# Decoder layer with gated segment attention, cross-attention and top-2 experts

A Trainium2 kernel in raw Bass, and a series of changes to it. Each change is traced through the code, then its result is given.

The kernel runs three phases, each written as one instruction stream per engine, with semaphores as the order between the engines. The attention phase walks sixteen heads over two half batches: Sync loads weights, Scalar and Pool split them into high and low parts, Tensor projects and multiplies, and Vector, with Scalar's Exp, does the softmax and the gating. The cross phase walks eight batches in two 64-row halves, with `q_sel` and `k_sel` holding the selected queries and keys that `scores` multiplies. The expert phase routes each token to two experts, scatters rows to DRAM by indirect DMA, runs tiles of 128 rows through two slots, and gathers the results back. Waits carry running counts such as `2 * b + ch + 1`, so each wait names the increment that makes a buffer full or free.

## The inputs

The reference program's inputs, by name, type and shape:

~~~text
x: float32 [8, 128, 256]
ctx_512: float32 [8, 128, 64]
L0_attn_Wq: float32 [256, 2048]
L0_attn_Wk: float32 [256, 2048]
L0_attn_Wv: float32 [256, 2048]
L0_attn_Wo: float32 [2048, 256]
L0_attn_betas: float32 [1, 16, 1, 128]
L0_xattn_Wq: float32 [256, 256]
L0_xattn_Wkv_expand: float32 [512, 64]
L0_xattn_Wout: float32 [256, 256]
L0_ffn_gate_kernel: float32 [256, 8]
L0_ffn_w0_kernel: float32 [8, 256, 512]
L0_ffn_w1_kernel: float32 [8, 256, 512]
L0_ffn_wo_kernel: float32 [8, 512, 256]
~~~

## The kernel

This version passes the check below. Parts that the changes do not touch are left out, as marked.

~~~python
from contextlib import ExitStack
import concourse.bass as bass
from concourse import mybir
F32 = mybir.dt.float32
F32R = mybir.dt.float32r
BF16 = mybir.dt.bfloat16
I32 = mybir.dt.int32
U32 = mybir.dt.uint32
ALU = mybir.AluOpType
ACT = mybir.ActivationFunctionType
AX = mybir.AxisListType
P = 128
BANK = 512
B, S, D = 8, 128, 256
KD = D // P
H, DK, SEG = 16, 128, 64
HB = 4
HALVES = B // HB
TOK = HB * S
GH = 4
NG = H // GH
NH, NGRP = HALVES * H, HALVES * NG
LN_EPS = 1e-5
MASKED = -3.0e38
ATT_SCALE = 1.0 / float(DK) ** 0.5
class Core:
    def __init__(self, nc, ctx):
        self.nc, self.ctx = nc, ctx
        self.psum = ctx.enter_context(nc.psum_tensor("psum", [P, 8 * BANK], F32))
# ... lines 30 to 34 left out
    def sb(self, name, shape, dt, ctx=None):
        return (ctx or self.ctx).enter_context(self.nc.sbuf_tensor(name, shape, dt))
    def sem(self, name):
        return self.ctx.enter_context(self.nc.semaphore(name))
# ... lines 39 to 46 left out
    def at(self, half, h):
        return not self.looped and self.half == half and self.h == h
# ... lines 49 to 56 left out
def attention_phase(c, x, betas, wqk, wv, wo, beta_dram):
    nc = c.nc
    phase = ExitStack()
    def sb(name, shape, dt):
        return c.sb(name, shape, dt, phase)
# ... lines 62 to 125 left out
    with nc.Block() as block:
        @block.sync
        def _(sp):
            xv = x.rearrange("b s d -> s b d")
            def load_qk(h, slot):
                sp.dma_start(qk_raw[:, slot, :], wqk[bass.ds(h, 1)].rearrange("a p n -> (a p) n")).then_inc(qk_loaded[slot], 16)
            def load_wv(g):
                sp.dma_start(wv_raw[:, :, :], wv[bass.ds(g, 1)].rearrange("a p (k n) -> (a p) k n", k=KD)).then_inc(wv_loaded, 16)
            sp.dma_start(c.x_sb[:, 0:HB, :], xv[:, 0:HB, :]).then_inc(x_loaded[0], 16)
            sp.dma_start(c.x_sb[:, HB:B, :], xv[:, HB:B, :]).then_inc(x_loaded[1], 16)
            load_qk(0, 0)
            load_wv(0)
            load_qk(1, 1)
            sp.dma_start(wo_sb[:, :, :], wo.rearrange("h v n -> v h n")).then_inc(wo_loaded, 16)
            def step(s):
                if s.half < HALVES - 1 or s.looped or s.h < H - 2:
                    ahead = s.h + 2 if s.looped else (s.h + 2) % H
                    sp.wait_ge(qk_lo_ready, s.n + 1)
                    load_qk(ahead, s.j % 2)
                if s.j == 1 and not s.at(HALVES - 1, H - 3):
                    sp.wait_ge(wv_lo_ready, s.group + 1)
                    load_wv(s.group - s.half * NG + 1 if s.looped else (s.group + 1) % NG)
            head_steps(sp, step)
        @block.gpsimd
        def _(pool):
            pool.dma_start(gate_in[:, :], betas.rearrange("a h b v -> (a h b) v")).then_inc(gate_loaded, 16)
            pool.memset(c.ident[:, :], 0.0).then_inc(ident_zeroed, 1)
            pool.memset(c.ident_b[:, :], 0.0).then_inc(ident_zeroed, 1)
            pool.memset(mask[:, :, :], 0.0).then_inc(ident_zeroed, 1)
            pool.memset(c.eps[:, :], LN_EPS).then_inc(consts_ready, 1)
            pool.wait_ge(ident_zeroed, 3)
            for m in (c.ident, c.ident_b):
                pool.affine_select(out=m[:, :], in_=m[:, :], compare_op=ALU.not_equal, fill=1.0, base=0,
                                   pattern=[[-1, P]], channel_multiplier=1).then_inc(consts_ready, 1)
            for seg in range(2):
                pool.wait_ge(consts_ready, 3 + seg)
                rows = mask[seg * SEG:(seg + 1) * SEG, :, :]
                pool.affine_select(out=rows, in_=rows, compare_op=ALU.is_ge, fill=MASKED, base=0,
                                   pattern=[[0, HB], [-1, SEG]], channel_multiplier=1).then_inc(consts_ready, 1)
            pool.wait_ge(consts_ready, 5)
            pool.wait_ge(gate_made, 2)
            pool.dma_start(beta_dram.rearrange("a h v -> h a v"), gate[:, :, :]).then_inc(gate_stored, 16)
            pool.wait_ge(gate_stored, 16)
            beta_rows = beta_dram.rearrange("a h v -> a (h v)")
            pool.dma_start(gate_x[0:SEG, :], beta_rows[0:1, :].to_broadcast([SEG, H * DK])).then_inc(gate_spread, 16)
            pool.dma_start(gate_x[SEG:P, :], beta_rows[1:2, :].to_broadcast([SEG, H * DK])).then_inc(gate_spread, 16)
            pool.dma_start(gate_y[:, :], beta_rows[1:2, :].to_broadcast([P, H * DK])).then_inc(gate_spread, 16)
            def split_qk(n, slot):
                pool.wait_ge(qk_hi_ready, n + 1)
                pool.tensor_tensor(qk_lo[:, slot, :], qk_raw[:, slot, :], qk_hi[:, slot, :], ALU.subtract).then_inc(qk_lo_ready, 1)
            def split_wv(group):
                pool.wait_ge(wv_hi_ready, group + 1)
                pool.tensor_tensor(wv_lo[:, :, :], wv_raw[:, :, :], wv_hi[:, :, :], ALU.subtract).then_inc(wv_lo_ready, 1)
            split_qk(0, 0)
            split_wv(0)
            split_qk(1, 1)
            def step(s):
                if s.half < HALVES - 1 or s.looped or s.h < H - 2:
                    split_qk(s.n + 2, s.j % 2)
                if s.j == 2 and not s.at(HALVES - 1, H - 2):
                    split_wv(s.group + 1)
            head_steps(pool, step)
        @block.scalar
        def _(act):
            act.wait_ge(gate_loaded, 16)
            act.activation(gate_exp[:, 0, :], gate_in[:, :], ACT.Exp, scale=-1.0).then_inc(gate_exped, 1)
            act.activation(gate_exp[:, 1, :], gate_in[:, :], ACT.Exp).then_inc(gate_exped, 1)
            act.wait_ge(var_ready, 1)
            act.wait_ge(consts_ready, 1)
            act.activation(std[:, :], meanvar[:, :, 1], ACT.Sqrt, bias=c.eps[:, :]).then_inc(std_ready, 1)
            def split_qk(n, pair, slot):
                act.wait_ge(qk_loaded[slot], pair * 16 + 16)
                act.activation(qk_hi[:, slot, :], qk_raw[:, slot, :], ACT.Copy).then_inc(qk_hi_ready, 1)
            def split_wv(group):
                act.wait_ge(wv_loaded, group * 16 + 16)
                act.activation(wv_hi[:, :, :], wv_raw[:, :, :], ACT.Copy).then_inc(wv_hi_ready, 1)
            def evacuate_qk(n):
                act.wait_ge(proj_done, n * 2 + 1)
                act.activation(qk[:, 0:TOK], q_ps[:, :], ACT.Copy).then_inc(qk_ready, 1)
                act.wait_ge(proj_done, n * 2 + 2)
                act.activation(qk[:, TOK + SEG:2 * TOK + SEG], k_ps[:, :], ACT.Copy).then_inc(qk_ready, 1)
                act.wait_ge(qk_ready, n * 2 + 2)
                act.activation(relu_neg[:, :, :, :], linear_in, ACT.Relu, scale=-1.0).then_inc(relu_ready, 1)
                act.wait_ge(relu_ready, n + 1)
                act.activation(exp_neg[:, :, :, :], relu_neg[:, :, :, :], ACT.Exp, scale=-1.0).then_inc(expneg_ready, 1)
            def transposed_x(half):
                for k in range(KD):
                    act.wait_ge(xt_done, half * KD + k + 1)
                    act.activation(xt_hi[:, k, half * TOK:(half + 1) * TOK], c.bank[4 + k][:, :], ACT.Copy).then_inc(xt_hi_ready, 1)
            split_qk(0, 0, 0)
            split_wv(0)
            transposed_x(0)
            split_qk(1, 0, 1)
            evacuate_qk(0)
            transposed_x(1)
            def step(s):
                act.wait_ge(shifted_ready, s.n + 1)
                act.activation(probs[:, :, :], shifted[:, :, :], ACT.Exp, scale=ATT_SCALE).then_inc(probs_ready, 1)
                if not s.at(HALVES - 1, H - 1):
                    evacuate_qk(s.n + 1)
                act.wait_ge(t_done, s.n + 1)
                act.activation(weights_t[:, :, :], t_ps, ACT.Copy).then_inc(wt_ready, 1)
                act.wait_ge(att_done, s.n + 1)
                if s.at(1, 0):
                    act.wait_ge(out_done, HB)
                act.activation(att[:, :, :, bass.ds(s.h, 1), :].rearrange("p c g h q -> p (h g) q c"),
                               att_ps.rearrange("p b (g q c) -> p (b g) q c", g=2, c=H), ACT.Copy).then_inc(att_ready, 1)
                if s.half < HALVES - 1 or s.looped or s.h < H - 2:
                    split_qk(s.n + 2, s.pair + 1, s.j % 2)
                if s.j == 2 and not s.at(HALVES - 1, H - 2):
                    act.wait_ge(v_done, s.group * HB + HB)
                    split_wv(s.group + 1)
            head_steps(act, step)
        @block.vector
        def _(dve):
            dve.memset(sigma[:, :, :, :], 1.0 / DK).then_inc(fills_ready, 1)
            dve.memset(sums[:, :, :], 1.0).then_inc(fills_ready, 1)
            dve.memset(weights[:, :, :, :], 0.0).then_inc(fills_ready, 1)
            dve.wait_ge(gate_exped, 2)
            dve.tensor_scalar(gate_exp[:, :, :], gate_exp[:, :, :], 1.0, None, ALU.add).then_inc(gate_made, 1)
            dve.wait_ge(gate_made, 1)
            dve.reciprocal(gate[:, :, :], gate_exp[:, :, :]).then_inc(gate_made, 1)
# ... lines 248 to 258 left out
            def normalise(half):
                for b in range(half * HB, (half + 1) * HB):
                    dve.tensor_scalar(xn[:, b, :], c.x_sb[:, b, :], meanvar[:, b, 0:1], rstd[:, b:b + 1],
                                      ALU.subtract, ALU.mult).then_inc(xn_ready, 1)
            def transposed_x(half):
                for k in range(KD):
# ... lines 265 to 268 left out
            def sigma_of(n):
                dve.wait_ge(expneg_ready, n + 1)
                dve.scalar_tensor_tensor(out=sigma[:, :, :, 0:SEG], in0=linear_in, scalar=1.0, in1=exp_neg[:, :, :, :],
                                         op0=ALU.add, op1=ALU.max).then_inc(sigma_ready, 1)
            def scaled_values(group, cols):
                for b in range(HB):
                    v_ps = c.bank[b % 2]
                    dve.wait_ge(v_done, group * HB + b + 1)
                    dve.tensor_tensor(v_x[:, b, :], v_ps[:, :], gate_x[:, cols], ALU.mult)
                    dve.tensor_tensor(v_y[:, b, :], v_ps[:, :], gate_y[:, cols], ALU.mult).then_inc(v_ready, 1)
            normalise(0)
            normalise(1)
# ... lines 281 to 285 left out
            def step(s):
                dve.wait_ge(soft_done, s.n + 1)
                dve.tensor_reduce(row_max[:, :], soft_ps, AX.X, ALU.max).then_inc(max_ready, 1)
                dve.wait_ge(max_ready, s.n + 1)
                dve.tensor_tensor(shifted[:, :, :], soft_ps, row_max[:, :].unsqueeze(2).to_broadcast([P, HB, SEG]),
                                  ALU.subtract).then_inc(shifted_ready, 1)
                dve.wait_ge(lin_done, s.n + 1)
                dve.tensor_reduce(sums[SEG:P, 1, :], lin_ps[SEG:P, :, :], AX.X, ALU.add)
                dve.wait_ge(probs_ready, s.n + 1)
                dve.tensor_reduce(sums[:, 0, :], probs[:, :, :], AX.X, ALU.add).then_inc(sums_ready, 1)
                dve.wait_ge(sums_ready, s.n + 1)
                dve.reciprocal(inv[:, :, :], sums[:, :, :]).then_inc(inv_ready, 1)
                dve.wait_ge(inv_ready, s.n + 1)
                if not s.at(0, 0):
                    dve.wait_ge(t_done, s.n)
                for seg in range(2):
                    rows = slice(seg * SEG, (seg + 1) * SEG)
                    dve.tensor_tensor(weights[rows, :, seg, :], probs[rows, :, :],
                                      inv[rows, 0, :].unsqueeze(2).to_broadcast([SEG, HB, SEG]), ALU.mult)
                dve.tensor_tensor(weights[SEG:P, :, 0, :], lin_ps[SEG:P, :, 0:SEG],
                                  inv[SEG:P, 1, :].unsqueeze(2).to_broadcast([SEG, HB, SEG]), ALU.mult).then_inc(weights_ready, 1)
                if s.at(1, 0):
                    add_output(0)
                if not s.at(HALVES - 1, H - 1):
                    sigma_of(s.n + 1)
                if s.j == GH - 1 and not s.at(HALVES - 1, H - 1):
                    first = s.group - s.half * NG + 1 if s.looped else (s.group + 1) % NG
                    scaled_values(s.group + 1, bass.ds(first * (GH * DK), GH * DK))
            def add_output(half):
                for b in range(HB):
                    dve.wait_ge(out_done, half * HB + b + 1)
                    rows = c.x_sb[:, half * HB + b, :]
                    dve.tensor_tensor(rows, rows, o_ps[b % 2][:, 0:D], ALU.add).then_inc(x_added, 1)
            head_steps(dve, step)
            add_output(HALVES - 1)
        @block.tensor
        def _(pe):
# ... lines 323 to 346 left out
            def project_values(n, half, group):
                pe.wait_ge(wv_lo_ready, group + 1)
                pe.wait_ge(qk_ready, n * 2 + 2)
                for b in range(HB):
# ... lines 351 to 353 left out
                    split_product(c.bank[b % 2][:, :], (xt_hi, xt_lo), (wv_hi, wv_lo),
                                  lambda t, k: t[:, k, at:at + S], lambda w, k: w[:, k, :]).then_inc(v_done, 1)
            def soft_scores(n):
                pe.wait_ge(qk_ready, n * 2 + 2)
# ... lines 358 to 365 left out
            def linear_scores(n):
                pe.wait_ge(sigma_ready, n + 1)
                for b in range(HB):
                    last = pe.matmul(lin_ps[SEG:P, b, :], sigma[:, 0, b, 0:SEG], sigma[:, 1, b, :], start=True, stop=True)
                last.then_inc(lin_done, 1)
# ... lines 371 to 389 left out
            def step(s):
                if s.j == 0:
                    pe.wait_ge(v_ready, s.group * HB + HB)
                if not s.at(HALVES - 1, H - 1):
                    next_half = s.half + 1 if s.at(s.half, H - 1) else s.half
                    if s.at(0, H - 1):
                        pe.wait_ge(xt_lo_ready, HALVES * KD)
                    project(s.n + 1, next_half, (s.j + 1) % 2, True)
                pe.wait_ge(weights_ready, s.n + 1)
                for b in range(HB):
                    last = pe.transpose(t_ps[:, b, :], weights[:, b, :, :].rearrange("p g t -> p (g t)"), c.ident[:, :])
                last.then_inc(t_done, 1)
                if not s.at(HALVES - 1, H - 1):
                    soft_scores(s.n + 1)
                pe.wait_ge(wt_ready, s.n + 1)
                if not s.at(0, 0):
                    pe.wait_ge(att_ready, s.n)
                cols = slice(s.j * DK, (s.j + 1) * DK)
                for b in range(HB):
                    pe.matmul(att_ps[:, b, 0:SEG], v_y[:, b, cols], weights_t[:, b, 0:SEG], start=True, stop=True)
                    last = pe.matmul(att_ps[:, b, SEG:S], v_x[:, b, cols], weights_t[:, b, SEG:S], start=True, stop=True)
                last.then_inc(att_done, 1)
                if not s.at(HALVES - 1, H - 1):
                    linear_scores(s.n + 1)
                    if s.j == GH - 1:
                        project_values(s.n + 1, next_half, s.group + 1)
                if s.at(s.half, H - 1):
                    output(s.half)
            head_steps(pe, step)
    phase.close()
NX, HD, L = 16, 16, 64
CROSS_SCALE = 1.0 / float(HD) ** 0.5
CH = NX // 2
ROWG = 32
def cross_phase(c, ctx_t, wq_t, wkv_t, wout_t):
    nc = c.nc
    phase = ExitStack()
    def sb(name, shape, dt):
        return c.sb(name, shape, dt, phase)
# ... lines 429 to 460 left out
    ln_chain, var_ready, std_ready, xn_ready = sem("x_ln_chain"), sem("x_var_ready"), sem("x_std_ready"), sem("x_xn_ready")
    kv_done, kv_ready = sem("x_kv_done"), sem("x_kv_ready")
    xt_done, xt_ready = sem("x_xt_done"), sem("x_xt_ready")
    q_done, q_ready, sel_ready = sem("x_q_done"), sem("x_q_ready"), sem("x_sel_ready")
    s_done, max_ready, shifted_ready = sem("x_s_done"), sem("x_max_ready"), sem("x_shifted_ready")
    probs_ready, t_done, t_ready = sem("x_probs_ready"), sem("x_t_done"), sem("x_t_ready")
    pv_done, inv_ready, heads_ready = sem("x_pv_done"), sem("x_inv_ready"), sem("x_heads_ready")
    ht_done, ht_ready, y_done, y_added = sem("x_ht_done"), sem("x_ht_ready"), sem("x_y_done"), sem("x_y_added")
    def chunk_heads(ch):
        return [(r * 4 + k * 2 + odd, 2 * ch + r, k, odd) for r in range(2) for k in range(KD) for odd in range(2)]
    def batches(eng, step):
        step(0, 0)
        with eng.Fori(1, B - 1) as b:
            step(b, None)
        step(B - 1, B - 1)
    with nc.Block() as block:
        @block.sync
        def _(sp):
            sp.dma_start(ctx_in[:, :, :], ctx_t.rearrange("b l s -> l b s")).then_inc(w_loaded, 16)
            sp.dma_start(wkv[:, :], wkv_t).then_inc(w_loaded, 16)
            sp.dma_start(wq[:, :, :], wq_t.rearrange("(k p) n -> p k n", p=P)).then_inc(w_loaded, 16)
            sp.dma_start(wout[:, :, :], wout_t.rearrange("(k p) n -> p k n", p=P)).then_inc(w_loaded, 16)
            c.load_experts(sp, zero_rows)
        @block.gpsimd
        def _(pool):
            pool.memset(zero_rows[:, :], 0.0).then_inc(c.zeros_made, 1)
            pool.wait_ge(c.zeros_made, 1)
            pool.memset(mask[:, :, :], 0.0).then_inc(consts, 1)
            pool.memset(v_aug[:, :, :, HD:HD + 1], 1.0).then_inc(consts, 1)
            pool.memset(parity[:, :], 0.0).then_inc(consts, 1)
            pool.wait_ge(consts, 3)
            pool.affine_select(out=mask[:, :, :], in_=mask[:, :, :], compare_op=ALU.is_ge, fill=MASKED, base=0,
                               pattern=[[0, 4], [-1, S]], channel_multiplier=1).then_inc(consts, 1)
            n = 4
            for odd in range(2):
                col = parity[:, odd:odd + 1]
                for start in range(HD * odd, P, 2 * HD):
                    for base, fill in ((start, 1.0), (start + HD, 0.0)):
                        if base < P:
                            pool.wait_ge(consts, n)
                            pool.affine_select(out=col, in_=col, compare_op=ALU.is_gt, fill=fill, base=base,
                                               pattern=[[0, 1]], channel_multiplier=-1).then_inc(consts, 1)
                            n += 1
            c.n_x_consts = n
            pool.wait_ge(consts, n)
        @block.scalar
        def _(act):
            for i in range(4):
                act.wait_ge(kv_done, i + 1)
                act.activation(k_t[:, i // 2, (i % 2) * BANK:(i % 2 + 1) * BANK], c.bank[i][:, :], ACT.Copy).then_inc(kv_ready, 1)
            for i in range(4):
                act.wait_ge(kv_done, 5 + i)
                act.activation(v_aug[:, 2 * i:2 * i + 2, :, 0:HD], c.bank[4 + i][:, :].rearrange("p (b h d) -> p b h d", b=2, h=NX),
                               ACT.Copy).then_inc(kv_ready, 1)
            act.wait_ge(var_ready, 1)
            act.activation(std[:, :], meanvar[:, :, 1], ACT.Sqrt, bias=c.eps[:, :]).then_inc(std_ready, 1)
            for i in range(4):
                act.wait_ge(q_done, i + 1)
                act.activation(q_t[:, i // 2, (i % 2) * BANK:(i % 2 + 1) * BANK], c.bank[4 + i][:, :], ACT.Copy).then_inc(q_ready, 1)
            def step(b, static):
                for ch in range(2):
                    u = 2 * b + ch
                    act.wait_ge(shifted_ready, u + 1)
                    if not static == 0:
                        act.wait_ge(t_done, u - 1)
                    act.activation(probs[:, ch, :, :], shifted[:, :, :], ACT.Exp, scale=CROSS_SCALE).then_inc(probs_ready, 1)
                    act.wait_ge(t_done, u + 1)
                    if not static == 0:
                        act.wait_ge(pv_done, u - 1)
                    act.activation(probs_t[:, ch, :, :], t_ps, ACT.Copy).then_inc(t_ready, 1)
                    if ch == 0 and static != 0:
                        head_columns(b - 1)
            def head_columns(b):
                act.wait_ge(ht_done, b + 1)
                act.activation(heads_t[:, :, :], ht_ps.rearrange("p (k s) -> p k s", k=KD), ACT.Copy).then_inc(ht_ready, 1)
            batches(act, step)
            head_columns(B - 1)
        @block.vector
        def _(dve):
            for b in range(B):
                dve.bn_stats(stats[:, b, :], c.x_sb[:, b, :]).then_inc(ln_chain, 1)
            for b in range(B):
                dve.wait_ge(ln_chain, b + 1)
                last = dve.bn_aggr(meanvar[:, b, :], stats[:, b, :])
            last.then_inc(var_ready, 1)
            dve.wait_ge(std_ready, 1)
            dve.reciprocal(rstd[:, :], std[:, :]).then_inc(ln_chain, 1)
            dve.wait_ge(ln_chain, B + 1)
            for b in range(B):
                dve.tensor_scalar(xn[:, b, :], c.x_sb[:, b, :], meanvar[:, b, 0:1], rstd[:, b:b + 1],
                                  ALU.subtract, ALU.mult).then_inc(xn_ready, 1)
            for i in range(4):
                dve.wait_ge(xt_done, i + 1)
                dve.tensor_copy(xn_t[:, i % 2, (i // 2) * BANK:(i // 2 + 1) * BANK], c.bank[i][:, :]).then_inc(xt_ready, 1)
            def select(b, ch):
                rows = slice(2 * ch * ROWG, 2 * (ch + 1) * ROWG)
                at = bass.ds(b * S, S)
                for odd in range(2):
                    dve.tensor_scalar(q_sel[rows, odd, :, :], q_t[rows, :, at], parity[rows, odd:odd + 1], None, ALU.mult)
                dve.tensor_copy(k_sel[rows, :, :], k_t[rows, :, at]).then_inc(sel_ready, 1)
            dve.wait_ge(q_ready, 4)
            dve.wait_ge(kv_ready, 4)
            dve.wait_ge(consts, c.n_x_consts)
            select(0, 0)
            select(0, 1)
            def step(b, static):
                for ch in range(2):
                    u = 2 * b + ch
                    dve.wait_ge(s_done, u + 1)
                    dve.tensor_reduce(row_max[:, ch, :], s_ps[ch], AX.X, ALU.max).then_inc(max_ready, 1)
                    dve.wait_ge(max_ready, u + 1)
                    if not (static == 0 and ch == 0):
                        dve.wait_ge(probs_ready, u)
                    dve.tensor_tensor(shifted[:, :, :], s_ps[ch], row_max[:, ch, :].unsqueeze(2).to_broadcast([P, CH, S]),
                                      ALU.subtract).then_inc(shifted_ready, 1)
                    if static != B - 1:
                        select(b + 1, ch)
                    if ch == 0 and static != 0:
                        normalise(b - 1)
                    if ch == 1 and static != 0:
                        add_output(b - 1)
            def normalise(b):
                dve.wait_ge(pv_done, 2 * b + 2)
                dve.reciprocal(inv[:, :], o_ps[:, :, HD]).then_inc(inv_ready, 1)
                dve.wait_ge(inv_ready, b + 1)
                dve.wait_ge(ht_done, b)
                dve.tensor_tensor(heads[:, :, :], o_ps[:, :, 0:HD], inv[:, :].unsqueeze(2).to_broadcast([P, NX, HD]),
                                  ALU.mult).then_inc(heads_ready, 1)
            def add_output(b):
                dve.wait_ge(y_done, b + 1)
                rows = c.x_sb[:, bass.ds(b, 1), :].rearrange("p b d -> p (b d)")
                dve.tensor_tensor(rows, rows, y_ps, ALU.add).then_inc(y_added, 1)
            batches(dve, step)
            normalise(B - 1)
            add_output(B - 1)
        @block.tensor
        def _(pe):
            pe.wait_ge(w_loaded, 64)
# ... lines 599 to 601 left out
            for i in range(4):
# ... lines 603 to 605 left out
                last.then_inc(kv_done, 1)
            pe.wait_ge(kv_ready, 4)
            for i in range(4):
                half, k = i // 2, i % 2
# ... lines 610 to 612 left out
                last.then_inc(xt_done, 1)
            pe.wait_ge(kv_ready, 8)
            pe.wait_ge(xt_ready, 4)
            for i in range(4):
                for k in range(KD):
                    last = pe.matmul(c.bank[4 + i][:, :], wq[:, k, (i // 2) * P:(i // 2 + 1) * P],
                                     xn_t[:, k, (i % 2) * BANK:(i % 2 + 1) * BANK], start=k == 0, stop=k == KD - 1)
                last.then_inc(q_done, 1)
            pe.wait_ge(q_ready, 4)
            pe.wait_ge(consts, c.n_x_consts)
            def scores(b, ch, first):
                if not first:
                    pe.wait_ge(shifted_ready, 2 * b + ch - 1)
                pe.wait_ge(sel_ready, 2 * b + ch + 1)
                for r in range(2):
                    pe.matmul(c.bank[2 * ch + r][:, :], c.ident_b[:, :], mask[:, :, :], start=True, stop=False,
                              skip_group_check=True)
                for place, group, k, odd in chunk_heads(ch):
                    rows = slice(group * ROWG, (group + 1) * ROWG)
                    last = pe.matmul(s_ps[ch][:, place, :], q_sel[rows, odd, k, :], k_sel[rows, k, :],
                                     start=False, stop=True, skip_group_check=True)
                last.then_inc(s_done, 1)
            def weigh(b, ch):
                pe.wait_ge(t_ready, 2 * b + ch + 1)
                if ch == 0:
                    pe.wait_ge(heads_ready, b)
# ... lines 639 to 642 left out
                last.then_inc(pv_done, 1)
            def transpose_weights(b, ch, first):
                pe.wait_ge(probs_ready, 2 * b + ch + 1)
                if not first:
                    pe.wait_ge(t_ready, 2 * b + ch)
                for place in range(CH):
                    last = pe.transpose(t_ps[:, place, :], probs[:, ch, place, :], c.ident[:, :])
                last.then_inc(t_done, 1)
            def transpose_heads(b):
                pe.wait_ge(heads_ready, b + 1)
                pe.wait_ge(y_added, b)
                for k in range(KD):
                    last = pe.transpose(ht_ps[:, k * S:(k + 1) * S], heads[:, k * CH:(k + 1) * CH, :].rearrange("p h d -> p (h d)"),
                                        c.ident[:, :])
                last.then_inc(ht_done, 1)
            def project(b):
                pe.wait_ge(ht_ready, b + 1)
                for k in range(KD):
                    last = pe.matmul(y_ps, heads_t[:, k, :], wout[:, k, :], start=k == 0, stop=k == KD - 1)
                last.then_inc(y_done, 1)
            scores(0, 0, True)
            def step(b, static):
                scores(b, 1, static == 0)
                if static != 0:
                    weigh(b - 1, 1)
                transpose_weights(b, 0, static == 0)
                if static != 0:
                    transpose_heads(b - 1)
                if static != B - 1:
                    scores(b + 1, 0, False)
                if static != 0:
                    project(b - 1)
                weigh(b, 0)
                transpose_weights(b, 1, False)
# ... lines 677 to 681 left out
NE, M = 8, 512
KM = M // P
TOPK = 2
TILES = (TOPK * B * S + NE * (P - 1)) // P + 1
EW = 2 * KD * M + KM * D
def expert_phase(c, gate_w, rows_dram, out_dram, out):
    nc = c.nc
    phase = ExitStack()
    def sb(name, shape, dt):
        return c.sb(name, shape, dt, phase)
# ... lines 692 to 750 left out
    gathered = [sem(f"e_gathered{i}") for i in range(B)]
    mixed, out_stored = sem("e_mixed"), sem("e_out_stored")
    def tiles(eng, step):
        with eng.Fori(0, TILES // 2 - 1) as turn:
            for slot in range(2):
                step(turn * 2 + slot, slot, turn, False)
        for slot in range(2):
            step(TILES - 2 + slot, slot, TILES // 2 - 1, True)
    with nc.Block() as block:
        @block.sync
        def _(sp):
            sp.dma_start(gate[:, :, :], gate_w.rearrange("(k p) e -> p k e", p=P)).then_inc(gate_loaded, 16)
            sp.wait_ge(scattered, 16 * TOPK * B)
            def load(tile, slot):
                sp.dma_start(x_rows[:, slot, :], rows_dram[bass.ds(tile * P, P), :]).then_inc(x_loaded[slot], 16)
            load(0, 0)
            load(1, 1)
            def step(tile, slot, pair, static):
                if not static:
                    sp.wait_ge(x_done, tile + 1)
                    load(tile + 2, slot)
                sp.wait_ge(y_ready, tile + 1)
                sp.dma_start(out_dram[bass.ds(tile * P, P), :], y_rows[:, slot, :]).then_inc(y_stored[slot], 16)
            tiles(sp, step)
            for b in range(B):
                sp.wait_ge(mixed, TOPK * (b + 1))
                sp.dma_start(out[b], c.x_sb[:, b, :]).then_inc(out_stored, 16)
            sp.wait_ge(out_stored, 16 * B)
        @block.gpsimd
        def _(pool):
            pool.memset(ones[:, :], 1.0).then_inc(consts, 1)
            pool.memset(before[:, :], 1.0).then_inc(consts, 1)
            pool.wait_ge(consts, 2)
            pool.affine_select(out=before[:, :], in_=before[:, :], compare_op=ALU.is_gt, fill=0.0, base=0,
                               pattern=[[1, P]], channel_multiplier=-1).then_inc(consts, 1)
            pool.wait_ge(consts, 3)
            pool.iota(iota_i[:, :], pattern=[[1, 32]], base=0, channel_multiplier=0).then_inc(iota_made, 1)
            pool.wait_ge(iota_made, 1)
            pool.wait_ge(rows_known, 1)
            pool.wait_ge(c.rows_cleared, 16)
            for b in range(B):
                for k in range(TOPK):
                    pool.indirect_dma_start(out=rows_dram, out_offset=bass.IndirectOffsetOnAxis(ap=row[:, k, b:b + 1], axis=0),
                                            in_=xn[:, b, :], in_offset=None).then_inc(scattered, 16)
            for slot in range(2):
                pool.wait_ge(y_stored[slot], 16 * (TILES // 2))
            for b in range(B):
                for k in range(TOPK):
                    pool.indirect_dma_start(out=picked[:, k, b, :], out_offset=None, in_=out_dram,
                                            in_offset=bass.IndirectOffsetOnAxis(ap=row[:, k, b:b + 1], axis=0)).then_inc(gathered[b], 16)
        @block.scalar
        def _(act):
            act.wait_ge(var_ready, 1)
            act.activation(std[:, :], meanvar[:, :, 1], ACT.Sqrt, bias=c.eps[:, :]).then_inc(std_ready, 1)
            act.wait_ge(diff_ready, 1)
            act.activation(ratio[:, :], diff[:, :], ACT.Exp).then_inc(ratio_ready, 1)
            def columns(tile, slot):
                act.wait_ge(x_done, tile + 1)
                act.activation(x_cols[:, slot, :, :], x_ps, ACT.Copy).then_inc(x_ready, 1)
            columns(0, 0)
            def step(tile, slot, pair, static):
                act.wait_ge(h_done, tile * 2 + 1)
                act.activation(silu[:, slot, :], h_ps[slot][0], ACT.Silu).then_inc(silu_ready, 1)
                if not (static and slot):
                    columns(tile + 1, 1 - slot)
                act.wait_ge(t_done, tile + 1)
                act.activation(inner_t[:, slot, :, :], t_ps, ACT.Copy).then_inc(t_ready, 1)
            tiles(act, step)
        @block.vector
        def _(dve):
# ... lines 821 to 829 left out
            for b in range(B):
                dve.tensor_scalar(xn[:, b, :], c.x_sb[:, b, :], meanvar[:, b, 0:1], rstd[:, b:b + 1],
                                  ALU.subtract, ALU.mult).then_inc(xn_ready, 1)
            for i in range(4):
                dve.wait_ge(xt_done, i + 1)
                dve.tensor_copy(xn_t[:, i % 2, (i // 2) * BANK:(i // 2 + 1) * BANK], c.bank[4 + i][:, :]).then_inc(xt_ready, 1)
            n_route = [0]
            def chained(instruction):
                n_route[0] += 1
                instruction.then_inc(route, 1)
                dve.wait_ge(route, n_route[0])
# ... lines 841 to 883 left out
            dve.tensor_copy(owner[:, :], owner_f[:, :]).then_inc(owner_known, 1)
            def step(tile, slot, pair, static):
                dve.wait_ge(h_done, tile * 2 + 2)
                dve.wait_ge(silu_ready, tile + 1)
                dve.tensor_tensor(inner[:, slot, :], h_ps[slot][1], silu[:, slot, :], ALU.mult).then_inc(inner_ready, 1)
                dve.wait_ge(y_done, tile + 1)
                if static:
                    dve.wait_ge(y_stored[slot], 16 * pair)
                else:
                    dve.wait_ge(y_stored[slot], pair * 16)
                dve.tensor_copy(y_rows[:, slot, :], y_ps[slot]).then_inc(y_ready, 1)
            tiles(dve, step)
            for b in range(B):
                dve.wait_ge(gathered[b], 16 * TOPK)
                for k in range(TOPK):
                    if k:
                        dve.wait_ge(mixed, TOPK * b + k)
                    dve.scalar_tensor_tensor(out=c.x_sb[:, b, :], in0=picked[:, k, b, :], scalar=share[:, k, b:b + 1],
                                             in1=c.x_sb[:, b, :], op0=ALU.mult, op1=ALU.add).then_inc(mixed, 1)
        @block.tensor
        def _(pe):
            for i in range(4):
                half, k = i // 2, i % 2
                pe.wait_ge(xn_ready, (half + 1) * HB)
                for b in range(HB):
                    last = pe.transpose(c.bank[4 + i][:, b * S:(b + 1) * S], xn[:, half * HB + b, k * P:(k + 1) * P], c.ident[:, :])
                last.then_inc(xt_done, 1)
            pe.wait_ge(gate_loaded, 16)
            pe.wait_ge(xt_ready, 4)
            for b in range(B):
                for k in range(KD):
                    last = pe.matmul(logit_ps[:, b, :], xn_t[:, k, b * S:(b + 1) * S], gate[:, k, :], start=k == 0, stop=k == KD - 1)
            last.then_inc(logits_done, 1)
            pe.wait_ge(consts, 3)
            pe.wait_ge(either_ready, 1)
            pe.matmul(rank_ps, before[:, :], either[:, :, :], start=True, stop=True)
            pe.matmul(total_ps, ones[:, :], either[:, :, :], start=True, stop=True).then_inc(counts_done, 1)
            def columns(tile, slot, pair, first):
                pe.wait_ge(x_loaded[slot], pair * 16 + 16)
                if not first:
                    pe.wait_ge(x_ready, tile)
                for k in range(KD):
                    last = pe.transpose(x_ps[:, k, :], x_rows[:, slot, k * P:(k + 1) * P], c.ident[:, :])
                last.then_inc(x_done, 1)
            def expand(tile, slot, first):
                at = pe.value_load(owner[0:1, bass.ds(tile, 1)], min_val=0, max_val=(NE - 1) * EW)
                pe.wait_ge(x_ready, tile + 1)
                for i in range(2):
                    if not first:
                        pe.wait_ge(inner_ready, tile - 1)
                    for k in range(KD):
                        last = pe.matmul(h_ps[slot][i], x_cols[:, slot, k, :], c.expert_w[:, bass.ds(at + (i * KD + k) * M, M)],
                                         start=k == 0, stop=k == KD - 1)
                    last.then_inc(h_done, 1)
                return at
            def reduce(tile, slot, pair):
                at = pe.value_load(owner[0:1, bass.ds(tile, 1)], min_val=0, max_val=(NE - 1) * EW)
                pe.wait_ge(inner_ready, tile + 1)
                pe.wait_ge(t_ready, tile)
                for m in range(KM):
                    last = pe.transpose(t_ps[:, m, :], inner[:, slot, m * P:(m + 1) * P], c.ident[:, :])
                last.then_inc(t_done, 1)
                pe.wait_ge(t_ready, tile + 1)
                pe.wait_ge(y_ready, pair * 2)
                for m in range(KM):
                    last = pe.matmul(y_ps[slot], inner_t[:, slot, m, :], c.expert_w[:, bass.ds(at + 2 * KD * M + m * D, D)],
                                     start=m == 0, stop=m == KM - 1)
                last.then_inc(y_done, 1)
            pe.wait_ge(owner_known, 1)
            pe.wait_ge(c.experts_loaded, 16 * NE)
            columns(0, 0, 0, True)
            expand(0, 0, True)
            def step(tile, slot, pair, static):
                if not (static and slot):
                    columns(tile + 1, 1 - slot, pair + slot, False)
                    expand(tile + 1, 1 - slot, False)
                reduce(tile, slot, pair)
            tiles(pe, step)
    phase.close()
def decoder_layer(nc, x, betas, wqk, wv, wo, ctx_t, xwq_t, xwkv_t, xwout_t, gate_w, expert_w, out):
    gates_dram = nc.dram_tensor("gates_dram", (2, H, DK), F32, kind="Internal").ap()
    rows_dram = nc.dram_tensor("rows_dram", (TILES * P, D), F32, kind="Internal").ap()
    out_dram = nc.dram_tensor("expert_out_dram", (TILES * P, D), F32, kind="Internal").ap()
    with ExitStack() as ctx:
        c = Core(nc, ctx)
        c.experts_loaded, c.rows_cleared, c.zeros_made = c.sem("experts_loaded"), c.sem("rows_cleared"), c.sem("zeros_made")
        attention_phase(c, x, betas, wqk, wv, wo, gates_dram)
        c.expert_w = c.sb("expert_w", [P, NE * EW], F32)
        def load_experts(sp, zero_rows):
            sp.wait_ge(c.zeros_made, 1)
            sp.dma_start(rows_dram.rearrange("(n p) d -> p n d", p=P), zero_rows[:, :].unsqueeze(1).to_broadcast([P, TILES, D])).then_inc(c.rows_cleared, 16)
            for e in range(NE):
                sp.dma_start(c.expert_w[:, e * EW:(e + 1) * EW], expert_w[e]).then_inc(c.experts_loaded, 16)
        c.load_experts = load_experts
        cross_phase(c, ctx_t, xwq_t, xwkv_t, xwout_t)
        expert_phase(c, gate_w, rows_dram, out_dram, out)
def kernel(x, ctx_512, L0_attn_Wq, L0_attn_Wk, L0_attn_Wv, L0_attn_Wo, L0_attn_betas, L0_xattn_Wq, L0_xattn_Wkv_expand,
# ... lines 981 to 984 left out
    def laid(a):
        return np.ascontiguousarray(a)
    def rows(w):
        w = np.asarray(w)
        lead = w.shape[:-2]
        w = w.reshape(*lead, w.shape[-2] // P, P, w.shape[-1])
        return np.moveaxis(w, -3, -2).reshape(*lead, P, -1)
    def by_head(w, n):
        w = np.asarray(w)
        return np.moveaxis(w.reshape(w.shape[0], H // n, n * DK), 1, 0)
# ... lines 995 to 1008 left out
    args = [nc.dram_tensor(f"in_{name}", a.shape, mybir.dt.from_np(a.dtype), kind="ExternalInput").ap() for name, a in arrays.items()]
    out = nc.dram_tensor("out_0", (B, S, D), F32, kind="ExternalOutput").ap()
# ... lines 1011 to 1014 left out
~~~

## The check

Each version is built for the chip and then run in the instruction-level simulator with its race detector on. The run must end, and the outputs must be finite and agree with the reference within bounds. A version can fail by a data race (a PSUM bank conflict among them), a semaphore race, a deadlock, NaN or inf, wrong values, a read of memory that it has not written, or a refusal by the build. The simulator fills memory that was never written with NaN and refuses most reads of bytes that still belong to an earlier tile.

## Change 1, to the kernel above

~~~diff
--- before.py
+++ after.py
@@ -503,6 +503,20 @@
                             n += 1
             c.n_x_consts = n
             pool.wait_ge(consts, n)
+            pool.wait_ge(q_ready, 4)
+            def step(b, static):
+                for ch in range(2):
+                    rows = slice(2 * ch * ROWG, 2 * (ch + 1) * ROWG)
+                    for odd in range(2):
+                        if static != 0:
+                            pool.wait_ge(s_done, 2 * b + ch - 1)
+                        if not (static == 0 and ch == 0 and odd == 0):
+                            pool.wait_ge(sel_ready, 6 * b + 3 * ch + odd)
+                        pool.tensor_scalar(q_sel[rows, odd, :, :], q_t[rows, :, bass.ds(b * S, S)],
+                                           parity[rows, odd:odd + 1], None, ALU.mult).then_inc(sel_ready, 1)
+                    pool.wait_ge(sel_ready, 6 * b + 3 * ch + 2)
+                    pool.tensor_copy(k_sel[rows, :, :], k_t[rows, :, bass.ds(b * S, S)]).then_inc(sel_ready, 1)
+            batches(pool, step)
         @block.scalar
         def _(act):
             for i in range(4):
@@ -552,17 +566,6 @@
             for i in range(4):
                 dve.wait_ge(xt_done, i + 1)
                 dve.tensor_copy(xn_t[:, i % 2, (i // 2) * BANK:(i // 2 + 1) * BANK], c.bank[i][:, :]).then_inc(xt_ready, 1)
-            def select(b, ch):
-                rows = slice(2 * ch * ROWG, 2 * (ch + 1) * ROWG)
-                at = bass.ds(b * S, S)
-                for odd in range(2):
-                    dve.tensor_scalar(q_sel[rows, odd, :, :], q_t[rows, :, at], parity[rows, odd:odd + 1], None, ALU.mult)
-                dve.tensor_copy(k_sel[rows, :, :], k_t[rows, :, at]).then_inc(sel_ready, 1)
-            dve.wait_ge(q_ready, 4)
-            dve.wait_ge(kv_ready, 4)
-            dve.wait_ge(consts, c.n_x_consts)
-            select(0, 0)
-            select(0, 1)
             def step(b, static):
                 for ch in range(2):
                     u = 2 * b + ch
@@ -573,8 +576,6 @@
                         dve.wait_ge(probs_ready, u)
                     dve.tensor_tensor(shifted[:, :, :], s_ps[ch], row_max[:, ch, :].unsqueeze(2).to_broadcast([P, CH, S]),
                                       ALU.subtract).then_inc(shifted_ready, 1)
-                    if static != B - 1:
-                        select(b + 1, ch)
                     if ch == 0 and static != 0:
                         normalise(b - 1)
                     if ch == 1 and static != 0:
@@ -623,7 +624,7 @@
             def scores(b, ch, first):
                 if not first:
                     pe.wait_ge(shifted_ready, 2 * b + ch - 1)
-                pe.wait_ge(sel_ready, 2 * b + ch + 1)
+                pe.wait_ge(sel_ready, 6 * b + 3 * ch + 3)
                 for r in range(2):
                     pe.matmul(c.bank[2 * ch + r][:, :], c.ident_b[:, :], mask[:, :, :], start=True, stop=False,
                               skip_group_check=True)
@@ -760,7 +761,8 @@
         @block.sync
         def _(sp):
             sp.dma_start(gate[:, :, :], gate_w.rearrange("(k p) e -> p k e", p=P)).then_inc(gate_loaded, 16)
-            sp.wait_ge(scattered, 16 * TOPK * B)
+            for i in range(TOPK * B):
+                sp.wait_ge(scattered, 16 * (i + 1))
             def load(tile, slot):
                 sp.dma_start(x_rows[:, slot, :], rows_dram[bass.ds(tile * P, P), :]).then_inc(x_loaded[slot], 16)
             load(0, 0)
~~~

The change moves the writes of `q_sel` and `k_sel` from Vector to Pool, counts `sel_ready` per instruction, and splits Sync's wait on `scattered` into sixteen rising waits. Two things are to be checked: whether each `s_done` and `sel_ready` wait names the count that orders Pool's writes against `scores`, and whether every intermediate value of `scattered` is well defined while several scatters may be in flight.

`scores(b, ch)` raises `s_done` to 2b+ch+1, and its groups 2ch and 2ch+1 are the 64 rows that Pool writes for that `ch`. Those rows were last read by `scores(b - 1, ch)`, which raised the count to 2b+ch-1, the value in `pool.wait_ge(s_done, 2 * b + ch - 1)`. Pool increments `sel_ready` three times per half batch, ending at 6b+3ch+3, the value `scores` waits for. The first place holds.

In `expert_phase` Pool issues `TOPK * B`, 16, indirect DMAs in a row, each with `.then_inc(scattered, 16)` and no wait between them. The Trainium skill's page "DMA: Bandwidth & Descriptors" says that sixteen engines each post a +1, and that DMAs in flight on one semaphore fill each other's counts.

So the count 16 in `sp.wait_ge(scattered, 16 * (i + 1))` at `i` 0 can be built from pieces of several scatters and belongs to no single one: a semaphore race. The last wait, for 256, still covers all sixteen, so a chip would not be harmed; only the detector's rule is broken.

Verdict: it fails with a semaphore race.

Result: the version failed with a semaphore race.

~~~text
SemaphoreRace: SP (I-3149) waits for semaphore $192 e_scattered >= 16, which can be met by Pool (I-3240) (incremented it to 16) and also by Pool (I-3282) (incremented it to 240): on hardware the wait may pass after either.
~~~

## Change 2, to the kernel above

~~~diff
--- before.py
+++ after.py
@@ -470,7 +470,8 @@
         return [(r * 4 + k * 2 + odd, 2 * ch + r, k, odd) for r in range(2) for k in range(KD) for odd in range(2)]
     def batches(eng, step):
         step(0, 0)
-        with eng.Fori(1, B - 1) as b:
+        step(1, 1)
+        with eng.Fori(2, B - 1) as b:
             step(b, None)
         step(B - 1, B - 1)
     with nc.Block() as block:
@@ -583,7 +584,6 @@
                 dve.wait_ge(pv_done, 2 * b + 2)
                 dve.reciprocal(inv[:, :], o_ps[:, :, HD]).then_inc(inv_ready, 1)
                 dve.wait_ge(inv_ready, b + 1)
-                dve.wait_ge(ht_done, b)
                 dve.tensor_tensor(heads[:, :, :], o_ps[:, :, 0:HD], inv[:, :].unsqueeze(2).to_broadcast([P, NX, HD]),
                                   ALU.mult).then_inc(heads_ready, 1)
             def add_output(b):
~~~

The change peels batch 1 out of the loop in `batches` for every engine and removes Vector's wait on `ht_done` from `normalise`. Two things are to be checked: whether the wait on `pv_done` in `normalise` still orders the write of `heads` after `transpose_heads` of the previous batch has read it, and whether `step(1, 1)` takes the same branches and semaphore counts as the loop body.

Tensor's `step` calls `weigh` so that `pv_done` counts 1 for `weigh(0, 0)`, 2 for `weigh(0, 1)`, 3 for `weigh(1, 0)`; in general `weigh(b, 0)` makes it 2b+1. In `step(b)` the call `transpose_heads(b - 1)`, the last reader of the old `heads`, stands ahead of `weigh(b, 0)`. The Trainium skill's page "TensorE: Matmul & The Clock Gate" states that matmuls complete in program order, and a transpose is a matmul. `dve.wait_ge(pv_done, 2 * b + 2)` therefore passes only after those reads are complete, and the write of `heads` behind it needs no `ht_done`.

The bodies test `static` only against 0 and `B - 1`, which is 7. The value 1 answers every such test as `None` does: equal to neither. All counts come from `b`, such as `u = 2 * b + ch`, giving 2 and 3 for batch 1. The loop then runs 2 to 6 and the tail takes 7, so each batch runs once and every engine using `batches` keeps the same totals.

Verdict: it passes the check.

Result: the version passed the check.

## Change 3, to the kernel above

~~~diff
--- before.py
+++ after.py
@@ -503,6 +503,20 @@
                             n += 1
             c.n_x_consts = n
             pool.wait_ge(consts, n)
+            pool.wait_ge(q_ready, 4)
+            def step(b, static):
+                for ch in range(2):
+                    rows = slice(2 * ch * ROWG, 2 * (ch + 1) * ROWG)
+                    for odd in range(2):
+                        if static != 0:
+                            pool.wait_ge(s_done, 2 * b + ch - 1)
+                        if not (static == 0 and ch == 0 and odd == 0):
+                            pool.wait_ge(sel_ready, 6 * b + 3 * ch + odd)
+                        pool.tensor_scalar(q_sel[rows, odd, :, :], q_t[rows, :, bass.ds(b * S, S)],
+                                           parity[rows, odd:odd + 1], None, ALU.mult).then_inc(sel_ready, 1)
+                    pool.wait_ge(sel_ready, 6 * b + 3 * ch + 2)
+                    pool.tensor_copy(k_sel[rows, :, :], k_t[rows, :, bass.ds(b * S, S)]).then_inc(sel_ready, 1)
+            batches(pool, step)
         @block.scalar
         def _(act):
             for i in range(4):
@@ -552,17 +566,6 @@
             for i in range(4):
                 dve.wait_ge(xt_done, i + 1)
                 dve.tensor_copy(xn_t[:, i % 2, (i // 2) * BANK:(i // 2 + 1) * BANK], c.bank[i][:, :]).then_inc(xt_ready, 1)
-            def select(b, ch):
-                rows = slice(2 * ch * ROWG, 2 * (ch + 1) * ROWG)
-                at = bass.ds(b * S, S)
-                for odd in range(2):
-                    dve.tensor_scalar(q_sel[rows, odd, :, :], q_t[rows, :, at], parity[rows, odd:odd + 1], None, ALU.mult)
-                dve.tensor_copy(k_sel[rows, :, :], k_t[rows, :, at]).then_inc(sel_ready, 1)
-            dve.wait_ge(q_ready, 4)
-            dve.wait_ge(kv_ready, 4)
-            dve.wait_ge(consts, c.n_x_consts)
-            select(0, 0)
-            select(0, 1)
             def step(b, static):
                 for ch in range(2):
                     u = 2 * b + ch
@@ -573,8 +576,6 @@
                         dve.wait_ge(probs_ready, u)
                     dve.tensor_tensor(shifted[:, :, :], s_ps[ch], row_max[:, ch, :].unsqueeze(2).to_broadcast([P, CH, S]),
                                       ALU.subtract).then_inc(shifted_ready, 1)
-                    if static != B - 1:
-                        select(b + 1, ch)
                     if ch == 0 and static != 0:
                         normalise(b - 1)
                     if ch == 1 and static != 0:
@@ -623,7 +624,7 @@
             def scores(b, ch, first):
                 if not first:
                     pe.wait_ge(shifted_ready, 2 * b + ch - 1)
-                pe.wait_ge(sel_ready, 2 * b + ch + 1)
+                pe.wait_ge(sel_ready, 6 * b + 3 * ch + 3)
                 for r in range(2):
                     pe.matmul(c.bank[2 * ch + r][:, :], c.ident_b[:, :], mask[:, :, :], start=True, stop=False,
                               skip_group_check=True)
~~~

The change moves the writes of `q_sel` and `k_sel` from Vector to Pool, and counts `sel_ready` three times per half batch. Two things are to be checked: whether Pool's `s_done` wait covers the last `scores` that reads the rows about to be overwritten, and whether Pool's wait on `q_ready` also orders its reads of `k_t` after their writes, without a `kv_ready` wait.

For a given `ch` Pool writes rows 0:64 or 64:128, and `scores(b, ch)` reads groups 2ch and 2ch+1 of 32 rows, the same half. Each `scores` call adds one to `s_done` on its last matmul, and matmuls complete in program order, so `scores(b - 1, ch)` makes the count 2(b-1)+ch+1, which is 2b+ch-1. Pool waits for that value before its first write of the half; batch 0 has no earlier reader. In the other direction, three chained increments end at 6b+3ch+3 after the `k_sel` copy, and `scores` waits for exactly that. The first place holds.

Scalar's first four `kv_ready` increments are its writes of `k_t`, and four more for `v_aug` bring the count to 8. Tensor passes `pe.wait_ge(kv_ready, 8)` before the matmuls that raise `q_done`, and Scalar waits for each `q_done` before the copy that raises `q_ready`. Reaching 4 in `pool.wait_ge(q_ready, 4)` therefore implies that `k_t` and `q_t` are both written. Pool's own `consts` wait covers `parity`.

Verdict: it passes the check.

Result: the version passed the check.

## Change 4, on top of change 3

~~~diff
--- before.py
+++ after.py
@@ -566,6 +566,17 @@
             for i in range(4):
                 dve.wait_ge(xt_done, i + 1)
                 dve.tensor_copy(xn_t[:, i % 2, (i // 2) * BANK:(i // 2 + 1) * BANK], c.bank[i][:, :]).then_inc(xt_ready, 1)
+            def select(b, ch):
+                rows = slice(2 * ch * ROWG, 2 * (ch + 1) * ROWG)
+                at = bass.ds(b * S, S)
+                for odd in range(2):
+                    dve.tensor_scalar(q_sel[rows, odd, :, :], q_t[rows, :, at], parity[rows, odd:odd + 1], None, ALU.mult)
+                dve.tensor_copy(k_sel[rows, :, :], k_t[rows, :, at]).then_inc(sel_ready, 1)
+            dve.wait_ge(q_ready, 4)
+            dve.wait_ge(kv_ready, 4)
+            dve.wait_ge(consts, c.n_x_consts)
+            select(0, 0)
+            select(0, 1)
             def step(b, static):
                 for ch in range(2):
                     u = 2 * b + ch
@@ -761,7 +772,8 @@
         @block.sync
         def _(sp):
             sp.dma_start(gate[:, :, :], gate_w.rearrange("(k p) e -> p k e", p=P)).then_inc(gate_loaded, 16)
-            sp.wait_ge(scattered, 16 * TOPK * B)
+            for i in range(TOPK * B):
+                sp.wait_ge(scattered, 16 * (i + 1))
             def load(tile, slot):
                 sp.dma_start(x_rows[:, slot, :], rows_dram[bass.ds(tile * P, P), :]).then_inc(x_loaded[slot], 16)
             load(0, 0)
@@ -937,15 +949,17 @@
                                          start=k == 0, stop=k == KD - 1)
                     last.then_inc(h_done, 1)
                 return at
-            def reduce(tile, slot, pair):
+            def reduce(tile, slot, first):
                 at = pe.value_load(owner[0:1, bass.ds(tile, 1)], min_val=0, max_val=(NE - 1) * EW)
                 pe.wait_ge(inner_ready, tile + 1)
-                pe.wait_ge(t_ready, tile)
+                if not first:
+                    pe.wait_ge(t_ready, tile)
                 for m in range(KM):
                     last = pe.transpose(t_ps[:, m, :], inner[:, slot, m * P:(m + 1) * P], c.ident[:, :])
                 last.then_inc(t_done, 1)
                 pe.wait_ge(t_ready, tile + 1)
-                pe.wait_ge(y_ready, pair * 2)
+                if not first:
+                    pe.wait_ge(y_ready, tile - 1)
                 for m in range(KM):
                     last = pe.matmul(y_ps[slot], inner_t[:, slot, m, :], c.expert_w[:, bass.ds(at + 2 * KD * M + m * D, D)],
                                      start=m == 0, stop=m == KM - 1)
@@ -958,7 +972,7 @@
                 if not (static and slot):
                     columns(tile + 1, 1 - slot, pair + slot, False)
                     expand(tile + 1, 1 - slot, False)
-                reduce(tile, slot, pair)
+                reduce(tile, slot, False)
             tiles(pe, step)
     phase.close()
 def decoder_layer(nc, x, betas, wqk, wv, wo, ctx_t, xwq_t, xwkv_t, xwout_t, gate_w, expert_w, out):
~~~

The change adds a `select` function and two calls of it on Vector, splits Sync's wait on `scattered`, and rewrites the `t_ready` and `y_ready` waits in `reduce`. Two things are to be checked: whether `q_sel`, `k_sel` and the counts of `sel_ready` stay ordered between Vector, Pool and `scores`, and whether `y_ready` at `tile - 1` is a valid wait that protects `y_ps[slot]` for every tile.

In the version it starts from, Pool's first `tensor_scalar` writes rows 0:64 of `q_sel` at `odd` 0, after its `consts` wait and `pool.wait_ge(q_ready, 4)`. Vector's new `select(0, 0)` writes the same bytes after waits on `q_ready`, `kv_ready` and `consts`. The `consts` wait reaches only Pool's last `affine_select`, which precedes that `tensor_scalar`, and Vector waits on no `sel_ready`. The same four `q_ready` increments release both engines, so two writes of one buffer stand unordered: a data race.

Vector's two extra `sel_ready` increments are a second fault: `scores(1, 0)` waits for 9 and passes on Pool's seventh, before the new `k_sel` copy. It comes after Vector's first write, which precedes either extra increment.

`y_ready` at `tile - 1` is the count left by the copy of tile-2, the previous reader of `y_ps[slot]`; at tile 0 it names -1, with no earlier reader. The sixteen `scattered` waits name counts shared by DMAs in flight, another fault. Both lie in `expert_phase`, behind the cross phase.

Verdict: it fails with a data race.

Result: the version failed with a data race.

~~~text
RaceCondition: Single-core race (core 0)
WRITE(x_q_sel) without proper synchronization with prior op WRITE(x_q_sel) which is Pool instruction #79, but this WRITE is only synchronized with Pool instructions through #78.
Prior Instruction I-2452 :  PL TensorScalarPtr wait:S[x_q_ready]>=4 out=[dt.float32@x_q_sel_set:[[512, 64], [1, 256]]] in=[dt.float32@x_q_t_set:[[2048, 64], [1024, 2], [1, 128]], dt.float32@x_parity_set:[[2, 64], [1, 1]]] op0=AluOpType.mult reverse0=False op1=AluOpType.bypass reverse1=False apply_transpose=False is_tensor_scalar_addr=False is_scalar_tensor_tensor=False is_tensor_tensor_scan=False negate_second_output=False  update:S[x_sel_ready]++1
[cut]
~~~
